# A change to a kernel

A Trainium2 kernel in raw Bass. Each change is traced through the code before it is run; then its result is given, and at the end why.

## The reference

~~~python
import numpy as np
import jax
import jax.numpy as jnp
def _softmax(x, axis=-1):
    return jax.nn.softmax(x, axis=axis)
def _gelu(x):
    return jax.nn.gelu(x, approximate=True)
def _silu(x):
    return jax.nn.silu(x)
def _sigmoid(x):
    return jax.nn.sigmoid(x)
def _layernorm(x, axis=-1, eps=1e-05):
    m = jnp.mean(x, axis=axis, keepdims=True)
    v = jnp.var(x, axis=axis, keepdims=True)
    return (x - m) / jnp.sqrt(v + eps)
def _scatter_add(tgt, idx, src, axis=0):
    return tgt.at[idx].add(src)
def _segment_sum(src, seg, n):
    return jax.ops.segment_sum(src, seg, n)
kernel_name = 'mk_adj_resnorm_d1_adj_r2_fc2b85'
def setup_inputs(seed: int=0):
    np.random.seed(seed)
    _w = jnp.asarray
    def _rec_inputs():
        import jax
        import jax.numpy as jnp
        _gk = jax.random.key(seed)
        x = -0.000929 + 1 * jax.random.normal(jax.random.fold_in(_gk, 1), (8192, 128), jnp.float32)
        _a = jax.random.bernoulli(jax.random.fold_in(_gk, 2), 0.000488281, (8192, 8192))
        _a = jnp.logical_or(_a, jnp.eye(8192, dtype=bool))
        _af = _a.astype(jnp.float32)
        _af = _af * jax.random.uniform(jax.random.fold_in(_gk, 3), (8192, 8192), jnp.float32, 0.05, 1)
        adj = _af
        return (x, adj)
    x, adj = _rec_inputs()
    def _L0_gnn_setup():
        import jax, jax.numpy as jnp
        import numpy as np
        N, D = (4096, 128)
        key = jax.random.key(seed)
        k1, k2 = jax.random.split(key)
        h = jax.random.normal(k1, (N, D), dtype=jnp.float32)
        adj = jax.random.uniform(k2, (N, N), dtype=jnp.float32)
        I = jnp.eye(N, dtype=jnp.float32)
        lambda_ = jnp.array(1.0, dtype=jnp.float32)
        return {'h': h, 'adj': adj, 'I': I, 'lambda_': lambda_}
    _L0_gnn_all = _L0_gnn_setup()
    _L0_gnn_in = {k: v for k, v in _L0_gnn_all.items() if k in ('lambda_',)}
    del _L0_gnn_all
    return {'x': x, 'adj': adj, 'L0_gnn_lambda_': _L0_gnn_in['lambda_']}
def reference(x, adj, L0_gnn_lambda_):
    import jax
    import jax.numpy as jnp
    def _L0_gnn_ref(h, adj, I, lambda_):
        import jax, jax.numpy as jnp
        import numpy as np
        N, D = (4096, 128)
        lambda_max = 1.0 + jax.nn.relu(lambda_)
        alpha = (2.0 * lambda_max - 2.0) / lambda_max
        beta = 2.0 / lambda_max
        Ak = alpha * I + beta * adj
        row_sum = Ak.sum(axis=1)
        d_inv_sqrt = jnp.power(row_sum, -0.5)
        d_inv_sqrt = jnp.where(jnp.isinf(d_inv_sqrt), 0.0, d_inv_sqrt)
        A = d_inv_sqrt[:, None] * Ak * d_inv_sqrt[None, :]
        return A @ h
    eye = jnp.eye(8192, dtype=adj.dtype)
    x = _layernorm(x + _L0_gnn_ref(x, adj, eye, L0_gnn_lambda_), axis=-1)
    return x
_drawn_inputs = setup_inputs
def setup_inputs(seed=0):
    import zlib
    import numpy as np
    out = dict(_drawn_inputs(seed))
    spreads = {}
    factors = {}
    for name, (base, spread) in spreads.items():
        noise = np.random.default_rng([zlib.crc32(name.encode()), seed]).standard_normal(out[name].shape)
        drawn = base * np.exp(spread * noise) if base else spread * noise
        out[name] = jnp.asarray(drawn.astype(out[name].dtype))
    for name, factor in factors.items():
        out[name] = (out[name] * factor).astype(out[name].dtype)
    return out
~~~

## The kernel

This version passes the check below.

~~~python
from contextlib import ExitStack
import concourse.bass as bass
from concourse import mybir
ALU = mybir.AluOpType
ACT = mybir.ActivationFunctionType
AXIS = mybir.AxisListType
F32 = mybir.dt.float32
F32R = mybir.dt.float32r
P = 128
K = 4
W = P * K
D = 128
HALF = 2 * W
EPS = 1e-5
SLOTS = 17
BAND = 4
HELD_MAX = 12
LEAD = 4
BANKS = 3
LAG = 2
HI_BUFS = 4
SPLIT_FROM = 3
EPI_SLOTS = 5
Y_BUFS = 4
RESIDENT = 4
TURN_LAG = 2
STATS_LAG = 4
NORM_LAG = 9
LOAD_US = 2.49
FLAT_FROM = 11
WIDE_FROM = 11
WIDE_SLOTS = 2
def due_step(r, c, np_):
    if c == np_ - 5:
        return np_ - 4 + r % 2
    if c == np_ - 4 and r < 4:
        return np_ - 2
    return c if c < np_ - 4 else np_ - 1
class Block:
    def __init__(self, r, c, flat=False):
        self.r, self.c, self.flat = r, c, flat
        self.sum_no = self.flat_no = self.piece = None
        self.opens = False
        self.m = None
        self.halves = []
        self.slot = self.round = None
        self.after_sum = self.after_flat = self.after_product = None
class Item:
    def __init__(self, r, blocks):
        self.r, self.blocks = r, blocks
        self.g = self.bank = self.resident = None
class Step:
    def __init__(self, t, np_, kept, places):
        self.t = t
        row = t + 1
        self.ups = [Block(row, c, (row, c) not in places) for c in range(np_ - 1, t, -1)] if row < np_ else []
        self.flats = [b for b in self.ups if b.flat]
        for j, b in enumerate(self.flats):
            b.piece = j
        self.sums = [b for b in self.ups if not b.flat]
        if self.sums:
            self.sums[0].opens = True
        self.ups = self.flats + self.sums
        held, below, again = [], [], []
        for r in range(row if t >= 0 else 0):
            due = [c for c in range(r, t + 1) if (c if (r, c) in kept else due_step(r, c, np_)) == t]
            if due:
                item = Item(r, [kept.get((r, c)) or Block(r, c) for c in due])
                (held if due == [t] and (r, t) in kept else again).append(item)
        if t >= 0:
            below = [Item(r, [Block(r, t)]) for r in range(row, np_)]
        if row == np_:
            again.sort(key=lambda x: (x.r < np_ - RESIDENT - 2, x.r))
        self.held, self.below, self.again = held, below, again
        self.items = held + below + again
        self.order = self.arrange()
    def arrange(self):
        ups = [("sum", b) for b in self.ups]
        held = [("mul", x) for x in self.held]
        rest = [("mul", x) for x in self.below + self.again]
        order = []
        if self.below and ups:
            order += [ups.pop(0), rest.pop(0)]
        lead = min(LEAD - 1, len(ups))
        while lead or held:
            if lead:
                order.append(ups.pop(0))
                lead -= 1
            if held:
                order.append(held.pop(0))
        while ups:
            if rest:
                order.append(rest.pop(0))
            order.append(ups.pop(0))
        order += rest
        if not self.ups:
            return order
        row = self.t + 1
        at = max(i for i, e in enumerate(order) if e[0] == "sum") + 1
        if self.below:
            at = max(at, 4)
        out, todo = order[:at] + [("fold", row)], ["rows", "scale", "ready"]
        for e in order[at:]:
            out.append(e)
            if e[0] == "mul" and todo:
                out.append((todo.pop(0), row))
        return out + [(k, row) for k in todo]
class Plan:
    def __init__(self, np_):
        self.np_ = np_
        kept = {}
        places = self.choose(np_)
        self.steps = []
        for t in range(-1, np_):
            st = Step(t, np_, kept, places)
            self.steps.append(st)
            for b in st.sums:
                kept[(b.r, b.c)] = b
        self.number()
        self.place()
    def choose(self, np_):
        held = set()
        load = [0] * (np_ + 1)
        for d in range(np_):
            for r in range(min(np_ - d, FLAT_FROM)):
                span = range(r, r + d + 1)
                if d < BAND or all(load[s] < HELD_MAX for s in span):
                    held.add((r, r + d))
                    for s in span:
                        load[s] += 1
        return held
    def split_quota(self, st):
        if st.t < SPLIT_FROM:
            return 0
        gathers = sum(x.r < self.np_ - RESIDENT for x in st.items)
        products = sum(len(x.blocks) for x in st.items)
        loads = len(st.ups) + sum(b.sum_no is None for x in st.items for b in x.blocks)
        vector = 0.6 * gathers + 2.44 * len(st.sums) + (6.2 if st.ups else 2.4 * self.np_)
        tensor = 3.41 * products + (1 if st.ups else 0.64 * self.np_)
        even = int((0.97 * tensor - vector) / 1.43)
        if st.t < self.np_ // 2:
            even = min(even, int((tensor - LOAD_US * loads + 4) / 0.31))
        return max(0, min(2 * products, even))
    def number(self):
        self.products, self.sums, self.flats, self.halves, self.loads = [], [], [], [], []
        self.split_end, self.plain_end = {}, {}
        self.at, self.release = {}, {}
        self.last_lower = {}
        self.gathers, self.half_step = [], []
        pos = 0
        for st in self.steps:
            quota = self.split_quota(st)
            oldest = st.t if st.ups else st.t - 1
            forced = [b for x in st.items for b in x.blocks if b.c < oldest]
            free = sum(len(x.blocks) for x in st.items) - len(forced)
            quota, done = max(0, min(quota - 2 * len(forced), 2 * free)), 0
            for kind, e in st.order:
                pos += 1
                if kind == "sum":
                    if e.flat:
                        e.flat_no = len(self.flats)
                        self.flats.append(e)
                    else:
                        e.sum_no = len(self.sums)
                        self.sums.append(e)
                    self.loads.append(e)
                    self.at[e] = self.release[e] = pos
                elif kind == "mul":
                    if e.r >= self.np_ - RESIDENT:
                        e.resident = e.r - (self.np_ - RESIDENT)
                    else:
                        e.g = len(self.gathers)
                        self.gathers.append(e)
                        e.bank = e.g % BANKS
                    for b in e.blocks:
                        b.m = len(self.products)
                        self.products.append(b)
                        if b.c < oldest:
                            split = 2
                        else:
                            done += 1
                            split = done * quota // free - (done - 1) * quota // free
                        for h in range(2 - split, 2):
                            b.halves.append((h, len(self.halves)))
                            self.halves.append(2 * b.m + h + 1)
                            self.half_step.append(st.t)
                        if split:
                            self.split_end[b.c] = 2 * b.m + 2
                        if split < 2:
                            self.plain_end[b.c] = 2 * b.m + 2
                        if b not in self.at:
                            self.loads.append(b)
                            self.at[b] = pos
                        self.release[b] = pos
                        if b.c == b.r - 1:
                            self.last_lower[b.r] = e
        self.wide_half = next(n for n, v in enumerate(self.half_step) if v >= WIDE_FROM)
        last = {}
        self.hi_user = []
        for n in range(len(self.halves)):
            self.hi_user.append(last.get(self.hi_buf(n)))
            last[self.hi_buf(n)] = n
        final = self.steps[-1]
        rotating = [x for x in final.items if x.g is not None]
        self.first_final = rotating[0].g
        for i, x in enumerate(rotating):
            x.bank = i % (BANKS - 1)
    def hi_buf(self, n):
        return n % HI_BUFS if n < self.wide_half else (n - self.wide_half) % (HI_BUFS + 2 * WIDE_SLOTS)
    def bank_free(self, x):
        if x.g >= self.first_final:
            return max(self.first_final, x.g - (BANKS - 2))
        return x.g - (BANKS - 1)
    def place(self):
        last = [None] * SLOTS
        rounds = [0] * SLOTS
        free = set(range(SLOTS))
        self.epi = self.wide = None
        wide = {b for st in self.steps if st.t >= WIDE_FROM for x in st.items for b in x.blocks}
        late = {b for st in self.steps[-2:] for x in st.items for b in x.blocks}
        def freed(s):
            return self.release[last[s]] if last[s] else 0
        for b in self.loads:
            if self.epi is None and b in late and b.sum_no is None:
                self.epi = sorted(free, key=freed)[:EPI_SLOTS]
                self.epi_before = [last[s] for s in self.epi]
                free -= set(self.epi)
            if self.wide is None and b in wide:
                self.wide = sorted(free, key=freed)[:WIDE_SLOTS]
                self.wide_before = [last[s] for s in self.wide]
                free -= set(self.wide)
            s = min(free, key=freed)
            assert freed(s) < self.at[b]
            if last[s]:
                if last[s].m is not None:
                    b.after_product = 2 * last[s].m + 2
                elif last[s].flat:
                    b.after_flat = last[s].flat_no + 1
                else:
                    b.after_sum = last[s].sum_no + 1
            rounds[s] += 1
            b.slot, b.round = s, rounds[s]
            last[s] = b
def flat_parts(j, n):
    run, parts = n * W, []
    lo, end = j * K * W, (j + 1) * K * W
    while lo < end:
        k = lo // run
        hi = min((k + 1) * run, end)
        parts.append((k, lo // (K * W) - k * run // (K * W), lo - j * K * W, hi - j * K * W))
        lo = hi
    return parts
def gnn_resnorm(nc, x, adj, flat, lam, out):
    N = x.shape[0]
    NP = N // W
    LAST = NP - 1
    plan = Plan(NP)
    flat_of = {st.t + 1: len(st.flats) for st in plan.steps}
    flat_from = {r: sum(flat_of[q] for q in range(r)) for r in flat_of}
    PARTS = max((p[1] + 1 for r, n in flat_of.items() for j in range(n) for p in flat_parts(j, n)), default=1)
    held_sums = {st.t + 1: len(st.sums) for st in plan.steps}
    sums_to = {st.t + 1: sum(len(v.sums) for v in plan.steps if v.t <= st.t) for st in plan.steps}
    final = plan.steps[-1]
    final_items = [e for _, e in final.order]
    final_blocks = [(e, b) for e, x in enumerate(final_items) for b in x.blocks]
    ends = {e: q for q, (e, _) in enumerate(final_blocks)}
    first_resident = NP - RESIDENT
    adj_rows = adj.rearrange("c r p f -> (c r p) f")
    x_rows = x.rearrange("(r p k) d -> (r p) (k d)", p=P, k=K)
    out_rows = out.rearrange("(r p k) d -> (r p) (k d)", p=P, k=K)
    with ExitStack() as ctx:
        def sb(name, shape, dtype=F32):
            return ctx.enter_context(nc.sbuf_tensor(name, shape, dtype))
        def ps(name, shape):
            return ctx.enter_context(nc.psum_tensor(name, shape, F32))
        def sem(name):
            return ctx.enter_context(nc.semaphore(name))
        acc = sb("acc", [P, first_resident * W])
        part = sb("part", [P, HALF])
        xin = sb("xin", [P, W])
        y = sb("y", [P, 2, W])
        y_hi = sb("y_hi", [P, Y_BUFS, W], F32R)
        y_lo = sb("y_lo", [P, Y_BUFS, W], F32R)
        hi = sb("hi", [P, HI_BUFS, HALF], F32R)
        neg_half = sb("neg_half", [P, K])
        neg_one = sb("neg_one", [P, K])
        eps = sb("eps", [P, K])
        ident = sb("ident", [P, P])
        lam_sb = sb("lam_sb", [P, 1])
        coef = sb("coef", [P, 8])
        alpha, beta = coef[:, 4:5], coef[:, 3:4]
        rs = sb("rs", [P, 5, K])
        flat_sum = sb("flat_sum", [P, NP, K, PARTS])
        flat_all = sb("flat_all", [P, K])
        row_all = sb("row_all", [P, K])
        base = sb("base", [P, K])
        d_all = sb("d_all", [P, NP * K])
        own = sb("own", [P, NP * K])
        nbr = sb("nbr", [P, NP * K])
        stats = sb("stats", [P, 2, K, 6])
        mv = sb("mv", [P, NP, K, 2])
        rstd = sb("rstd", [P, NP, K])
        shift = sb("shift", [P, NP, K])
        var_eps = sb("var_eps", [P, K])
        nmean = sb("nmean", [P, K])
        with ExitStack() as early:
            slots = [early.enter_context(nc.sbuf_tensor(f"slot{s}", [P, K * W], F32)) for s in range(SLOTS)]
        slots_r = [sb(f"slot_r{s}", [P, K * W], F32R) for s in range(SLOTS)]
        prod = ps("prod", [P, BANKS * 512])
        row_ps = ps("row_ps", [P, 512])
        resident = ps("resident", [P, RESIDENT * 512])
        slot_loaded = [sem(f"slot_loaded{s}") for s in range(SLOTS)]
        x_loaded = sem("x_loaded")
        xe_loaded = [sem(f"xe_loaded{e}") for e in range(NP)]
        lam_loaded = sem("lam_loaded")
        pool_set = sem("pool_set")
        ident_set = sem("ident_set")
        dve_chain = sem("dve_chain")
        pool_chain = sem("pool_chain")
        summed = sem("summed")
        flat_summed = sem("flat_summed")
        folded = sem("folded")
        row_summed = sem("row_summed")
        pow_asked = sem("pow_asked")
        pow_done = sem("pow_done")
        x_centred = sem("x_centred")
        y_ready = sem("y_ready")
        y_parts = sem("y_parts")
        hi_ready = sem("hi_ready")
        lo_ready = sem("lo_ready")
        multiplied = sem("multiplied")
        gathered = sem("gathered")
        scales_ready = sem("scales_ready")
        staged = sem("staged")
        own_scaled = sem("own_scaled")
        transposed = sem("transposed")
        mixed = sem("mixed")
        stats_done = sem("stats_done")
        norm_ready = sem("norm_ready")
        normed = sem("normed")
        stored = sem("stored")
        def adj_block(b):
            if b.flat:
                return flat[flat_from[b.r] + b.piece]
            return adj_rows[(b.c * NP + b.r) * P:(b.c * NP + b.r + 1) * P, :]
        def bank(x):
            if x.resident is not None:
                return resident[:, x.resident * 512:(x.resident + 1) * 512]
            return prod[:, x.bank * 512:(x.bank + 1) * 512]
        def hi_part(n, dtype=F32R):
            j = plan.hi_buf(n)
            if j < HI_BUFS:
                return hi[:, j, :] if dtype == F32R else hi[:, j, :].bitcast(F32)
            s, cols = plan.wide[(j - HI_BUFS) // 2], slice(j % 2 * HALF, (j % 2 + 1) * HALF)
            return slots_r[s][:, cols] if dtype == F32R else slots_r[s][:, cols].bitcast(F32)
        def panel(r):
            if r < first_resident:
                return acc[:, r * W:(r + 1) * W]
            j = r - first_resident
            return slots[plan.epi[K]][:, j * W:(j + 1) * W]
        def turned(e):
            return row_ps[:, :] if e % 2 else prod[:, (BANKS - 1) * 512:BANKS * 512]
        def wait_load(eng, b):
            eng.wait_ge(slot_loaded[b.slot], 16 * b.round)
        def slot_free(eng, b):
            if b.m is not None:
                eng.wait_ge(multiplied, 2 * b.m + 2)
            elif b.flat:
                eng.wait_ge(flat_summed, b.flat_no + 1)
            else:
                eng.wait_ge(summed, b.sum_no + 1)
        def own_x(e):
            return slots[plan.epi[e // K]][:, e % K * W:(e % K + 1) * W]
        def by_k(ap):
            return ap.rearrange("p (k d) -> p k d", k=K)
        block = ctx.enter_context(nc.Block())
        @block.sync
        def _(sp):
            def load_x(r):
                if r >= 1:
                    sp.wait_ge(y_ready, r)
                sp.dma_start(xin[:, :], x_rows[r * P:(r + 1) * P, :]).then_inc(x_loaded, 16)
            def load(b):
                if b.after_sum is not None:
                    sp.wait_ge(summed, b.after_sum)
                if b.after_flat is not None:
                    sp.wait_ge(flat_summed, b.after_flat)
                if b.after_product is not None:
                    sp.wait_ge(multiplied, b.after_product)
                sp.dma_start(slots[b.slot][:, :], adj_block(b)).then_inc(slot_loaded[b.slot], 16)
            def load_own(e, x):
                slot_free(sp, plan.epi_before[e // K])
                sp.dma_start(own_x(e), x_rows[x.r * P:(x.r + 1) * P, :]).then_inc(xe_loaded[e], 16)
            sp.dma_start(lam_sb[:, :], lam[0:1, 0:1].to_broadcast([P, 1])).then_inc(lam_loaded, 16)
            load_x(0)
            for st in plan.steps:
                for n, (kind, e) in enumerate(st.order):
                    if kind == "sum":
                        load(e)
                    elif kind == "mul":
                        for b in e.blocks:
                            if b.sum_no is None:
                                load(b)
                    if n == 8 and 0 <= st.t < LAST:
                        load_x(st.t + 1)
                if st.t == LAST - 1:
                    for e, x in enumerate(final_items):
                        load_own(e, x)
            for e, x in enumerate(final_items):
                sp.wait_ge(normed, e + 1)
                sp.dma_start(out_rows[x.r * P:(x.r + 1) * P, :], own_x(e)).then_inc(stored, 16)
            sp.wait_ge(stored, NP * 16)
        @block.tensor
        def _(pe):
            def product(x, b):
                p, q = b.c % 2, b.c % Y_BUFS
                first, last = b is x.blocks[0], b is x.blocks[-1]
                begins = first and (x.resident is None or b.c == 0)
                if len(b.halves) < 2:
                    pe.wait_ge(y_ready, b.c + 1)
                if first and x.resident is None and plan.bank_free(x) > 0:
                    pe.wait_ge(gathered, plan.bank_free(x))
                wait_load(pe, b)
                split = [h for h, _ in b.halves]
                plain = [k for k in range(K) if k // 2 not in split]
                done = 0
                for k in plain:
                    done += 1
                    mm = pe.matmul(bank(x), y[:, p, k * D:(k + 1) * D], slots[b.slot][:, k * W:(k + 1) * W],
                                   start=(begins and done == 1), stop=(last and done == K),
                                   skip_group_check=x.resident is not None)
                    if k % 2:
                        mm.then_inc(multiplied, 1)
                for h, n in b.halves:
                    pe.wait_ge(y_parts, b.c - SPLIT_FROM + 1)
                    pe.wait_ge(lo_ready, n + 1)
                    for j in range(2):
                        done += 1
                        k = 2 * h + j
                        cols = slice(k * D, (k + 1) * D)
                        hi_k = hi_part(n)[:, j * W:(j + 1) * W]
                        pe.matmul(bank(x), y_hi[:, q, cols], hi_k, start=(begins and done == 1), stop=False,
                                  skip_group_check=x.resident is not None)
                        pe.matmul(bank(x), y_hi[:, q, cols], slots_r[b.slot][:, k * W:(k + 1) * W],
                                  start=False, stop=False, skip_group_check=x.resident is not None)
                        mm = pe.matmul(bank(x), y_lo[:, q, cols], hi_k, start=False, stop=(last and done == K),
                                       skip_group_check=x.resident is not None)
                    mm.then_inc(multiplied, 1)
            def row_sums(r):
                pe.wait_ge(folded, r + 1)
                if r == 0:
                    pe.wait_ge(ident_set, 1)
                n = P if held_sums[r] else 1
                for k in range(K):
                    mm = pe.transpose(row_ps[:, k * P:k * P + n], part[:n, k:W:K], ident[:n, :n])
                mm.then_inc(row_summed, 1)
            def turn(e):
                x = final_items[e]
                if x.resident is None:
                    pe.wait_ge(gathered, x.g + 1)
                else:
                    pe.wait_ge(staged, sum(v.resident is not None for v in final_items[:e + 1]))
                if e == 0:
                    pe.wait_ge(gathered, plan.first_final)
                if e >= 2:
                    pe.wait_ge(mixed, e - 1)
                for k in range(K):
                    mm = pe.transpose(turned(e)[:, k * P:(k + 1) * P], panel(x.r)[:, k::K], ident[:, :])
                mm.then_inc(transposed, 1)
            for st in plan.steps[:-1]:
                for kind, e in st.order:
                    if kind == "mul":
                        for b in e.blocks:
                            product(e, b)
                    elif kind == "rows":
                        row_sums(e)
            for q, (e, b) in enumerate(final_blocks):
                product(final_items[e], b)
                for f, end in ends.items():
                    if end + TURN_LAG == q:
                        turn(f)
            for f, end in ends.items():
                if end + TURN_LAG >= len(final_blocks):
                    turn(f)
        @block.vector
        def _(dve):
            link_count = [0]
            gather_count = [0]
            def link(ins):
                link_count[0] += 1
                ins.then_inc(dve_chain, 1)
                dve.wait_ge(dve_chain, link_count[0])
            dve.wait_ge(lam_loaded, 16)
            link(nc.vector.tensor_scalar(coef[:, 0:1], lam_sb[:, :], 0.0, 1.0, ALU.max, ALU.add))
            link(nc.vector.reciprocal(coef[:, 1:2], coef[:, 0:1]))
            link(nc.vector.tensor_scalar(coef[:, 2:3], coef[:, 0:1], 2.0, -2.0, ALU.mult, ALU.add))
            link(nc.vector.tensor_scalar(beta, coef[:, 1:2], 2.0, None, ALU.mult))
            link(nc.vector.tensor_tensor(alpha, coef[:, 2:3], coef[:, 1:2], ALU.mult))
            def block_sum(b):
                src = slots[b.slot][:, :]
                wait_load(dve, b)
                if b.opens:
                    if b.r >= 1:
                        dve.wait_ge(row_summed, b.r)
                    nc.vector.tensor_tensor(part[:, :], src[:, :HALF], src[:, HALF:], ALU.add).then_inc(summed, 1)
                else:
                    dve.wait_ge(summed, b.sum_no)
                    link(nc.vector.tensor_tensor(part[:, :], part[:, :], src[:, :HALF], ALU.add))
                    nc.vector.tensor_tensor(part[:, :], part[:, :], src[:, HALF:], ALU.add).then_inc(summed, 1)
            def split_lo(b):
                for h, n in b.halves:
                    cols = slice(h * HALF, (h + 1) * HALF)
                    dve.wait_ge(hi_ready, n + 1)
                    nc.vector.tensor_tensor(slots_r[b.slot][:, cols], slots[b.slot][:, cols],
                                            hi_part(n, F32), ALU.subtract).then_inc(lo_ready, 1)
            def gather(x):
                if x.resident is None:
                    dve.wait_ge(multiplied, 2 * x.blocks[-1].m + 2)
                    nc.vector.tensor_tensor(panel(x.r), panel(x.r), bank(x), ALU.add).then_inc(gathered, 1)
            def gather_to(count):
                while gather_count[0] < count:
                    gather(plan.gathers[gather_count[0]])
                    gather_count[0] += 1
            def low_row(r):
                x = plan.last_lower[r]
                if x.resident is None:
                    gather_to(x.g + 1)
                    dve.wait_ge(gathered, x.g + 1)
                    lower = panel(r)
                else:
                    dve.wait_ge(multiplied, 2 * x.blocks[-1].m + 2)
                    lower = bank(x)
                if held_sums[r]:
                    dve.wait_ge(summed, sums_to[r])
                    return nc.vector.tensor_tensor(part[0:1, :W], part[0:1, :W], lower[0:1, :], ALU.add)
                dve.wait_ge(row_summed, r)
                return nc.vector.tensor_copy(part[0:1, :W], lower[0:1, :])
            def fold(r):
                if flat_of[r]:
                    dve.wait_ge(flat_summed, flat_from[r] + flat_of[r])
                    link(nc.vector.tensor_reduce(flat_all[:, :], flat_sum[:, r, :, :], AXIS.X, ALU.add))
                    nc.vector.tensor_scalar(base[:, :], flat_all[:, :], beta, alpha, ALU.mult, ALU.add)
                if held_sums[r]:
                    dve.wait_ge(summed, sums_to[r])
                    ins = nc.vector.tensor_tensor(part[:, :W], part[:, :W], part[:, W:], ALU.add)
                    if r >= 1:
                        link(ins)
                        ins = low_row(r)
                else:
                    ins = low_row(r)
                ins.then_inc(folded, 1)
            def scale(r):
                dve.wait_ge(row_summed, r + 1)
                if held_sums[r]:
                    link(nc.vector.tensor_reduce(row_all[:, :], by_k(row_ps[:, :]), AXIS.X, ALU.add))
                    row = row_all[:, :]
                else:
                    row = row_ps[:, 0:W:P]
                if flat_of[r]:
                    link(nc.vector.scalar_tensor_tensor(rs[:, 0, :], row, beta, base[:, :], ALU.mult, ALU.add))
                else:
                    link(nc.vector.tensor_scalar(rs[:, 0, :], row, beta, alpha, ALU.mult, ALU.add))
                link(nc.vector.tensor_scalar(rs[:, 1, :], rs[:, 0, :], 0.0, None, ALU.is_equal))
                nc.vector.tensor_tensor(rs[:, 2, :], rs[:, 0, :], rs[:, 1, :], ALU.add).then_inc(pow_asked, 1)
                link(nc.vector.tensor_scalar(rs[:, 3, :], rs[:, 1, :], -1.0, 1.0, ALU.mult, ALU.add))
            def ready(r):
                dve.wait_ge(pow_done, r + 1)
                d = d_all[:, r * K:(r + 1) * K]
                link(nc.vector.tensor_tensor(d, rs[:, 4, :], rs[:, 3, :], ALU.mult))
                dve.wait_ge(x_centred, r + 1)
                if r >= 2:
                    dve.wait_ge(multiplied, max(plan.plain_end.get(r - 2, 0), plan.split_end.get(r - Y_BUFS, 0)))
                nc.vector.tensor_tensor(by_k(y[:, r % 2, :])[:, :, 1:], by_k(xin[:, :])[:, :, 1:],
                                        d.unsqueeze(2).to_broadcast([P, K, D - 1]), ALU.mult).then_inc(y_ready, 1)
                if r >= SPLIT_FROM:
                    dve.wait_ge(y_ready, r + 1)
                    link(nc.vector.tensor_copy(y_hi[:, r % Y_BUFS, :], y[:, r % 2, :]))
                    nc.vector.tensor_tensor(y_lo[:, r % Y_BUFS, :], y[:, r % 2, :],
                                            y_hi[:, r % Y_BUFS, :].bitcast(F32), ALU.subtract).then_inc(y_parts, 1)
            def panel_stats(e):
                b, r = e % 2, final_items[e].r
                z = own_x(e)
                dve.wait_ge(transposed, e + 1)
                dve.wait_ge(own_scaled, e + 1)
                for k in range(K):
                    cols = slice(k * D + 1, (k + 1) * D)
                    ins = nc.vector.scalar_tensor_tensor(z[:, cols], turned(e)[:, cols],
                                                         nbr[:, r * K + k:r * K + k + 1], z[:, cols],
                                                         ALU.mult, ALU.add)
                ins.then_inc(mixed, 1)
                dve.wait_ge(mixed, e + 1)
                for k in range(K):
                    ins = nc.vector.bn_stats(stats[:, b, k, :], z[:, k * D:(k + 1) * D])
                link(ins)
                for k in range(K):
                    ins = nc.vector.bn_aggr(mv[:, e, k, :], stats[:, b, k, :])
                ins.then_inc(stats_done, 1)
            dve.wait_ge(pool_set, 1)
            for st in plan.steps[:-1]:
                for kind, e in st.order:
                    if kind == "sum":
                        if not e.flat:
                            block_sum(e)
                    elif kind == "mul":
                        for b in e.blocks:
                            split_lo(b)
                        if e.g is not None:
                            gather_to(e.g - LAG + 1)
                    elif kind == "fold":
                        fold(e)
                    elif kind == "scale":
                        scale(e)
                    elif kind == "ready":
                        ready(e)
            dve.wait_ge(y_ready, NP)
            nc.vector.tensor_scalar(nbr[:, :], d_all[:, :], beta, None, ALU.mult)
            link(nc.vector.tensor_tensor(own[:, :], d_all[:, :], d_all[:, :], ALU.mult))
            link(nc.vector.tensor_scalar(own[:, :], own[:, :], alpha, 1.0, ALU.mult, ALU.add))
            nc.vector.sem_inc(scales_ready, 1)
            gather_to(plan.first_final)
            for q, (e, b) in enumerate(final_blocks):
                split_lo(b)
                for f, end in ends.items():
                    if end + LAG == q and final_items[f].g is not None:
                        gather_to(final_items[f].g + 1)
                    if end + STATS_LAG == q:
                        panel_stats(f)
            for f, end in ends.items():
                if end + LAG >= len(final_blocks) and final_items[f].g is not None:
                    gather_to(final_items[f].g + 1)
                if end + STATS_LAG >= len(final_blocks):
                    panel_stats(f)
        @block.gpsimd
        def _(pool):
            link_count = [0]
            def link(ins):
                link_count[0] += 1
                ins.then_inc(pool_chain, 1)
                pool.wait_ge(pool_chain, link_count[0])
            nc.gpsimd.memset(neg_half[:, :], -0.5)
            nc.gpsimd.memset(neg_one[:, :], -1.0)
            nc.gpsimd.memset(eps[:, :], EPS)
            nc.gpsimd.memset(y[:, :, :], 1.0)
            nc.gpsimd.memset(flat_sum[:, :, :, :], 0.0)
            link(nc.gpsimd.memset(ident[:, :], 0.0))
            nc.gpsimd.affine_select(out=ident[:, :], in_=ident[:, :], compare_op=ALU.not_equal, fill=1.0,
                                    base=0, pattern=[[-1, P]], channel_multiplier=1).then_inc(ident_set, 1)
            nc.gpsimd.memset(acc[:, :], 0.0).then_inc(pool_set, 1)
            pool.wait_ge(pool_set, 1)
            def centre(r):
                pool.wait_ge(x_loaded, 16 * (r + 1))
                v = by_k(xin[:, :])
                nc.gpsimd.tensor_tensor(v[:, :, 1:], v[:, :, 1:], v[:, :, 0:1].to_broadcast([P, K, D - 1]),
                                        ALU.subtract).then_inc(x_centred, 1)
            def power(r):
                pool.wait_ge(pow_asked, r + 1)
                nc.gpsimd.tensor_tensor(rs[:, 4, :], rs[:, 2, :], neg_half[:, :], ALU.pow).then_inc(pow_done, 1)
            def scale_own(e):
                r = final_items[e].r
                pool.wait_ge(xe_loaded[e], 16)
                z = by_k(own_x(e))
                nc.gpsimd.tensor_tensor(z, z, own[:, r * K:(r + 1) * K].unsqueeze(2).to_broadcast([P, K, D]),
                                        ALU.mult).then_inc(own_scaled, 1)
            def norm_scales(e):
                pool.wait_ge(stats_done, e + 1)
                link(nc.gpsimd.tensor_tensor(var_eps[:, :], mv[:, e, :, 1], eps[:, :], ALU.add))
                nc.gpsimd.tensor_tensor(nmean[:, :], mv[:, e, :, 0], neg_one[:, :], ALU.mult)
                link(nc.gpsimd.tensor_tensor(rstd[:, e, :], var_eps[:, :], neg_half[:, :], ALU.pow))
                nc.gpsimd.tensor_tensor(shift[:, e, :], nmean[:, :], rstd[:, e, :],
                                        ALU.mult).then_inc(norm_ready, 1)
            centre(0)
            for r in range(NP):
                power(r)
                if r + 1 < NP:
                    centre(r + 1)
            pool.wait_ge(scales_ready, 1)
            for e in range(NP):
                scale_own(e)
            for e in range(NP):
                norm_scales(e)
        @block.scalar
        def _(act):
            def split_hi(b):
                for h, n in b.halves:
                    wait_load(act, b)
                    if plan.hi_user[n] is not None:
                        act.wait_ge(multiplied, plan.halves[plan.hi_user[n]])
                    elif plan.hi_buf(n) >= HI_BUFS:
                        slot_free(act, plan.wide_before[(plan.hi_buf(n) - HI_BUFS) // 2])
                    nc.scalar.activation(hi_part(n), slots[b.slot][:, h * HALF:(h + 1) * HALF],
                                         ACT.Copy).then_inc(hi_ready, 1)
            def flat_sums(b):
                wait_load(act, b)
                for k, j, lo, hi_ in flat_parts(b.piece, flat_of[b.r]):
                    part_of = slots[b.slot][:, lo:hi_]
                    ins = nc.scalar.activation(part_of, part_of, ACT.Copy, accum_out=flat_sum[:, b.r, k, j:j + 1])
                ins.then_inc(flat_summed, 1)
            def stage(x):
                if x.resident == 0:
                    slot_free(act, plan.epi_before[K])
                act.wait_ge(multiplied, 2 * x.blocks[-1].m + 2)
                nc.scalar.activation(panel(x.r), bank(x), ACT.Copy).then_inc(staged, 1)
            def normalise(e):
                z = own_x(e)
                act.wait_ge(norm_ready, e + 1)
                for k in range(K):
                    ins = nc.scalar.activation(z[:, k * D:(k + 1) * D], z[:, k * D:(k + 1) * D], ACT.Identity,
                                               bias=shift[:, e, k:k + 1], scale=rstd[:, e, k:k + 1])
                ins.then_inc(normed, 1)
            act.wait_ge(pool_set, 1)
            for st in plan.steps[:-1]:
                for kind, e in st.order:
                    if kind == "sum":
                        if e.flat:
                            flat_sums(e)
                    elif kind == "mul":
                        for b in e.blocks:
                            split_hi(b)
            for q, (e, b) in enumerate(final_blocks):
                split_hi(b)
                for f, end in ends.items():
                    if end + 1 == q and final_items[f].resident is not None:
                        stage(final_items[f])
                    if end + NORM_LAG == q:
                        normalise(f)
            for f, end in ends.items():
                if end + 1 >= len(final_blocks) and final_items[f].resident is not None:
                    stage(final_items[f])
                if end + NORM_LAG >= len(final_blocks):
                    normalise(f)
def kernel(x, adj, L0_gnn_lambda_):
    import numpy as np
    import concourse.bacc as bacc
    from concourse.bass_utils import run_bass_kernel_spmd
    x, adj, lam = np.asarray(x), np.asarray(adj), np.asarray(L0_gnn_lambda_)
    NP = x.shape[0] // W
    blocks = adj.reshape(NP, W, NP, P, K).transpose(2, 0, 3, 4, 1).reshape(NP, NP, P, K * W)
    flats = []
    for st in Plan(NP).steps:
        if st.flats:
            rows = adj[(st.t + 1) * W:(st.t + 2) * W].reshape(P, K, NP, W)[:, :, [b.c for b in st.flats], :]
            flats.append(rows.reshape(P, len(st.flats), K * W).transpose(1, 0, 2))
    arrays = {"x_dram": np.ascontiguousarray(x), "adj_dram": np.ascontiguousarray(blocks),
              "flat_dram": np.ascontiguousarray(np.concatenate(flats)),
              "lam_dram": np.ascontiguousarray(lam.reshape(1, 1))}
    nc = bacc.Bacc("TRN2", target_bir_lowering=False, num_devices=1)
    args = [nc.dram_tensor(n, a.shape, mybir.dt.from_np(a.dtype), kind="ExternalInput").ap()
            for n, a in arrays.items()]
    out = nc.dram_tensor("out_dram", x.shape, F32, kind="ExternalOutput").ap()
    gnn_resnorm(nc, *args, out)
    r = run_bass_kernel_spmd(nc, [arrays], core_ids=[0])
    return r.results[0]["out_dram"]
~~~

## The check

Each version is built for the chip and then run in the instruction-level simulator with its race detector on. The run must end, and the outputs must be finite and agree with the reference within bounds. A version can fail by a data race, a semaphore race, a deadlock, NaN or inf, wrong values, a read of memory that it has not written, or a refusal by the build. The simulator fills memory that was never written with NaN and refuses most reads of bytes that still belong to an earlier tile.

## Change 1, to the kernel above

~~~diff
--- before.py
+++ after.py
@@ -16,16 +16,16 @@
 BAND = 4
 HELD_MAX = 12
 LEAD = 4
-BANKS = 3
-LAG = 2
+BANKS = 4
+LAG = 3
 HI_BUFS = 4
 SPLIT_FROM = 3
 EPI_SLOTS = 5
 Y_BUFS = 4
-RESIDENT = 4
-TURN_LAG = 2
-STATS_LAG = 4
-NORM_LAG = 9
+RESIDENT = 3
+TURN_LAG = 3
+STATS_LAG = 5
+NORM_LAG = 10
 LOAD_US = 2.49
 FLAT_FROM = 11
 WIDE_FROM = 11
@@ -48,7 +48,7 @@
 class Item:
     def __init__(self, r, blocks):
         self.r, self.blocks = r, blocks
-        self.g = self.bank = self.resident = None
+        self.g = self.before = self.bank = self.resident = None
 class Step:
     def __init__(self, t, np_, kept, places):
         self.t = t
@@ -170,6 +170,7 @@
                         e.resident = e.r - (self.np_ - RESIDENT)
                     else:
                         e.g = len(self.gathers)
+                        e.before = next((v.g for v in reversed(self.gathers) if v.r == e.r), None)
                         self.gathers.append(e)
                         e.bank = e.g % BANKS
                     for b in e.blocks:
@@ -515,6 +516,8 @@
                                             hi_part(n, F32), ALU.subtract).then_inc(lo_ready, 1)
             def gather(x):
                 if x.resident is None:
+                    if x.before is not None:
+                        dve.wait_ge(gathered, x.before + 1)
                     dve.wait_ge(multiplied, 2 * x.blocks[-1].m + 2)
                     nc.vector.tensor_tensor(panel(x.r), panel(x.r), bank(x), ALU.add).then_inc(gathered, 1)
             def gather_to(count):
~~~

### Trace

**Step 1. The hunks.**
- Constants: `BANKS` 3→4 (`prod` becomes 4 banks, rotation `e.g % BANKS`, `bank_free`, `turned`), `LAG` 2→3 (when DVE gathers), `RESIDENT` 4→3 (`resident` PSUM, `first_resident` 12→13, `acc` width, the sort of the last step, gather counts in `split_quota`), `TURN_LAG` 3, `STATS_LAG` 5, `NORM_LAG` 10.
- `Item` gains `before`.
- `number` sets `e.before` to the g of the newest earlier gather of the same row.
- `gather` waits `gathered >= x.before + 1`, on DVE.

**Step 2. Space.** PSUM: `prod` 4 + `row_ps` 1 + `resident` 3 = 8 banks, which is all of them.

SBUF per partition: 17 slots of 8192 = 139264 (`slots_r` aliases them); `acc` 13·2048 = 26624; `part` 4096; `xin` 2048; `y` 4096; `y_hi` and `y_lo` 16384; `hi` 16384. Sum 208896.
Small tensors: eight of 16 B = 128, `ident` 512, `lam_sb` 4, `coef` 32, `rs` 80, `d_all`/`own`/`nbr` 768, `stats` 192, `mv` 512, `rstd` and `shift` 512. Sum 2740.

`flat_sum` is 256·PARTS. In `choose`, row 0 holds c = 0..4, so n = 11 flats; run k=1 covers units 11..21, pieces 2..5, so PARTS = 4 and 1024 B. Total 212660. The Trainium skill's SBUF page gives about 208 KiB usable, about 212,800, so under 200 B are left. Rounding each tensor to 32 B would add 172, about what is left. Coarser padding is not visible; a small risk remains.

**Step 3. Does a bank get overwritten before its gather, outside the last step?** Item g uses bank g%4, last used by g-4. PE waits `gathered >= g - (BANKS - 1)` = g-3, which means gathers 0..g-4 are complete. For g=3 the value is 0 and no wait is made: bank 3 is fresh. For g=4 the wait is 1, gather 0. Closed.

Does DVE supply it? After item g-1, `gather_to(e.g - LAG + 1)` reaches g-3 gathers. That call precedes item g, and it waits only for products up to g-4. No cycle.

**Step 4. Same row in two gathers close together.** DVE reads and writes `panel(x.r)`. With three banks, the product's bank wait ordered everything up to g-3; now only up to g-4, so a repeat at distance 3 would lose its order. The VectorE page warns that a same-engine read-after-write needs a semaphore. The added `dve.wait_ge(gathered, x.before + 1)` supplies it: gathers issue in g order, each increments `gathered` by 1, and the earlier one is already issued, so the wait cannot hang. `reversed(self.gathers)` runs before the append, so `before` cannot be the item itself.

**Step 5. Row 12 leaves PSUM residence.** `panel(12)` = `acc[:, 6144:6656]`, inside 13·512 = 6656, zeroed by the Pool memset before `pool_set`. `bank(x)` uses `prod`, and `begins` is true for each first block.
`low_row(12)` takes the rotating branch: `gather_to(x.g + 1)`, then `dve.wait_ge(gathered, x.g + 1)`, so the read of `lower[0:1]` sees c = 0..11 summed. `last_lower[12]` is the first `below` item of step 11, placed before the fold. Residents 13..15 get indices 0..2; `slots[plan.epi[K]]` takes three of its four panels.

**Step 6. Last-step order.** The sort key gives rows 11,12,13,14,15,0..10. By `due_step` and the held set, block counts are 4,4,3,2,1, then 3 for rows 0..3, 4 for rows 4..8, 3 for row 9, 1 for row 10. Ends: 3,7,10,12,13,16,19,22,25,29,33,37,41,45,48,49; 50 blocks.

Rotating items get banks i%3 (rows 11, 12, 0 → 0, 1, 2). `bank_free` = max(first_final, g-2): the previous user g-3 is gathered at g-2. The first three wait first_final, so all older users of banks 0..2 are gone.
`turned` for even e is bank 3, used by no final item; `turn(0)` waits `gathered >= first_final`, which clears its old user. Odd e uses `row_ps`; `turn(1)` comes after block 10, and block 3 (c=15) already waited on row 15's y, behind the last `row_ps` read. For e≥2, `mixed >= e-1` frees the shared bank.

**Step 7. Can the new lags make a cycle?** `turn(f)` follows block end+3 on PE and needs DVE's gather at iteration end+3, which needs `split_lo` of that same block and a product already finished. For e0: gather at q=6, turn after product 6. Closed.

`turn(e)` also needs statistics e-2 at DVE iteration end(e-2)+5. Since end(e) ≥ end(e-2)+2, that is no later than end(e)+3. The tight case is e4: end 13, turn after 16, statistics e2 at 15. When both fall in one iteration (e15: 49+3 against 45+5, both in the tail), the loop over f runs statistics 13 before gather 15. `turn(13)` is at 48, inside the loop.
Tail on DVE: statistics 13; gather and statistics 14; gather and statistics 15. PE tail: turns 14, 15, waiting for `mixed` 13 and 14. They interleave without a cycle.

ACT: `stage` at end+1 (11, 13, 14) after `split_hi`, waiting on products already reachable; `turn(2)` at 13 waits `staged` 1. `normalise` at end+10 waits on statistics at end+5, whose `split_lo` blocks ACT has already served. A new product waiting for a gather three rotating items back needs DVE iteration ≤ its own q. No cycle.

**Step 8. Split quota.** More gathers lower `quota`, moving halves. `halves`, `hi_user`, `plain_end`, `split_end` and the waits on them are all rebuilt from the same plan, and forced splits still rest on `b.c < oldest`. Slot choice uses order positions; only the last step's order moves, and each of its blocks is loaded and released at its own item, so `freed(s) < self.at[b]` keeps holding. `epi_before` and `wide_before` still name released users.

**Step 9. Weighing.** The riskiest access is the read-modify-write of `panel(x.r)` at distance 3, closed by the new `gathered` wait; bank reuse is closed by `bank_free`. The tight SBUF total is the remaining doubt. A pass is forecast, with a build refusal for space as the next likeliest result.

Verdict before the run: it passes the check (chance of passing: 88 in 100).

### Result

The version passed the check. It also gave the right result on a Trainium2 chip.

## Why change 1 passed

A near version failed with a data race:

~~~text
RaceCondition: Single-core race (core 0)
READ(acc) without proper synchronization with prior op WRITE(acc) which is DVE instruction #569, but this READ is only synchronized with DVE instructions through #565.
Prior Instruction I-5516 : DVE TensorTensor wait:S[multiplied]>=360 out=[dt.float32@acc_set+5120:[[6656, 128], [1, 512]]] in=[dt.float32@acc_set+5120:[[6656, 128], [1, 512]], dt.float32@prod_set+1024:[[2048, 128], [1, 512]]] op=AluOpType.add  update:S[gathered]++1
[cut]
~~~

From that version to this one:

~~~diff
--- before.py
+++ after.py
@@ -49,5 +49,5 @@
     def __init__(self, r, blocks):
         self.r, self.blocks = r, blocks
-        self.g = self.bank = self.resident = None
+        self.g = self.before = self.bank = self.resident = None
 class Step:
     def __init__(self, t, np_, kept, places):
@@ -171,4 +171,5 @@
                     else:
                         e.g = len(self.gathers)
+                        e.before = next((v.g for v in reversed(self.gathers) if v.r == e.r), None)
                         self.gathers.append(e)
                         e.bank = e.g % BANKS
@@ -516,4 +517,6 @@
             def gather(x):
                 if x.resident is None:
+                    if x.before is not None:
+                        dve.wait_ge(gathered, x.before + 1)
                     dve.wait_ge(multiplied, 2 * x.blocks[-1].m + 2)
                     nc.vector.tensor_tensor(panel(x.r), panel(x.r), bank(x), ALU.add).then_inc(gathered, 1)
~~~

The riskiest place is `panel(x.r)`, which each gather of a row reads and writes, with gathers of one row close together. Recounting the plan gives 176 products in steps 0 to 10. Step 11 then gives rows 12, 8, 9, 10, so row 10 is product 179 and gather 146: `wait:S[multiplied]>=360`, `acc_set+5120` and `prod_set+1024` (row 10, bank 2) all match.

Row 10's next gather is 148, two later, and is likely the cut reader. PE's bank wait for item 148 is `gathered` at 145, which covers gathers 0 to 144. That cannot order 146.

In the passing kernel a gap of two was not covered by the bank wait either. With `LAG = 2`, row 10's earlier gather came before `scale` and `ready` of step 12, whose `link` waits stood between the two. With `LAG = 3` gather 146 is issued only after `ready`, and no such wait is left between.

The added `dve.wait_ge(gathered, x.before + 1)` waits for 147 there, so 146 is complete. The near version lacks only this wait and the `before` that feeds it. The rule is on the VectorE page and in the message: DVE program order does not make a read-after-write safe.

The trace in hindsight. The forecast was right; step 4 decided it by naming the new wait. Step 9 is false in "the read-modify-write of `panel(x.r)` at distance 3": the pair that the message's row, bank and count point to is gathers 146 and 148, distance 2. Step 4 therefore credits the bank wait alone; at distance 2 three banks gave no order, and the `link` waits of `scale` and `ready` did, until `LAG` moved the gather behind them. The wait closes any distance.

The SBUF sum (212660 B), the last step's 50 blocks and their ends recount correctly. The result settles the doubt over space: the build accepted it. No step rested on left-out lines. The near version on a chip: not run.

To carry over. When a change raises the lag or bank count of DVE accumulations, list the closest repeats of one accumulator and find the wait that orders each pair, including incidental chain waits that the new lag may move out from between them.
